# A change to a kernel

A Trainium2 kernel in raw Bass. Each change is traced through the code before it is run; then its result is given, and at the end why.

## The inputs

The reference program's inputs, by name, type and shape:

~~~text
x: float32 [8, 64, 128, 128]
L0_conv_ds_w3: float32 [4, 64, 64, 3, 3]
L0_conv_ds_b3: float32 [4, 64]
L0_conv_ds_w1: float32 [4, 64, 64]
L0_conv_ds_b1: float32 [4, 64]
L0_conv_kg_w1: float32 [8, 16]
L0_conv_kg_b1: float32 [8]
L0_conv_kg_w2: float32 [144, 8]
L0_conv_kg_b2: float32 [144]
L0_conv_lk_filter: float32 [16, 16, 13, 13]
L0_conv_fus_w: float32 [64, 64]
L0_conv_fus_b: float32 [64]
L0_conv_fin_w: float32 [64, 64]
L0_conv_fin_b: float32 [64]
L1_conv_w3: float32 [64, 64, 3, 3]
L1_conv_b3: float32 [64]
L1_conv_w5: float32 [64, 64, 5, 5]
L1_conv_b5: float32 [64]
L1_conv_wr: float32 [64, 10, 1, 1]
L1_conv_br: float32 [64]
~~~

## The kernel

This version passes the check below. Parts that the changes do not touch are left out, as marked.

~~~python
from contextlib import ExitStack
import numpy as np
import concourse.bass as bass
from concourse import mybir
F32 = mybir.dt.float32
F32R = mybir.dt.float32r
ALU = mybir.AluOpType
ACT = mybir.ActivationFunctionType
AX = mybir.AxisListType
P = 128
B, C, H, W = 8, 64, 128, 128
ATT = 16
# ... lines 13 to 16 left out
NPAIR = H // 2
# ... lines 18 to 21 left out
SIDE = {1: 64, 2: 32, 3: 16}
# ... lines 23 to 28 left out
class Steps:
    def __init__(self, sem, per_image):
        self.sem, self.per, self.n = sem, per_image, 0
    def start(self, image):
        self.base, self.n = self.per * image, 0
    def done(self, ins):
        ins.then_inc(self.sem, 1)
        self.n += 1
        assert self.n <= self.per
    def wait(self, eng):
        eng.wait_ge(self.sem, self.base + self.n)
    def at(self, eng, image, n):
        eng.wait_ge(self.sem, self.per * image + n)
def conv_kernel(nc, x, w3t, w1t, w1, b3, b1, kgw1t, kgb1, kgw2, kgb2, lkt, fus, fusb, fint, finb,
# ... lines 43 to 49 left out
    with ExitStack() as ctx:
        def sb(name, shape, dt=F32, stack=ctx):
            return stack.enter_context(nc.sbuf_tensor(name, shape, dt))
        spent = []
        def sem(name, stack=ctx):
# ... lines 55 to 68 left out
        gn0 = sb("gn0", [P, B, 2])
        gn1 = gn0
        mid = ctx.enter_context(ExitStack())
        def mb(name, shape, dt=F32):
            return sb(name, shape, dt, mid)
        lk_h = mb("lk_h", [P, NPB, NCB, P], F32R)
        lk_l = mb("lk_l", [P, NPB, NCB, P], F32R)
        lk_base = mb("lk_base", [P, ND, P])
        idt0_h = mb("idt0_h", [P, P], F32R)
        idt0_l = mb("idt0_l", [P, P], F32R)
        gar = mb("gar", [P, C])
        w1a = mb("w1a", [P, LEVELS, ATT])
        b1a = mb("b1a", [P, LEVELS])
# ... lines 82 to 88 stand in the diff
        cor_w = mb("cor_w", [P, 2, C])
        edge_b = mb("edge_b", [P, 256])
        tapm = mb("tapm", [P, ND * 8, 9])
        chm = mb("chm", [P, ATT])
        slm = mb("slm", [P, 8])
        gav = mb("gav", [P, P])
        bz = mb("bz", [P, 1])
        small = mb("small", [P, 64])
        dcoef = mb("dcoef", [P, ND * 8])
        dker = mb("dker", [P, ND * P])
        dtap = dker[:, 0:ND * 8 * 9].rearrange("p (m t) -> p m t", t=9)
        kerr = mb("kerr", [P, 4, 9])
        stat = mb("stat", [P, 16, 6])
        rsum = mb("rsum", [P, 4])
        pooled = mb("pooled", [ATT, 4])
        hdn = mb("hdn", [ATT // 2, 4])
# ... lines 105 to 108 left out
        def alone(eng):
            eng.sem_inc(passed, 1)
        with ExitStack() as st:
# ... lines 112 to 139 left out
            steps = Steps(sem("l1_s", st), 200)
# ... lines 141 to 159 left out
            with nc.Block() as block:
# ... lines 161 to 194 left out
                def _(act):
                    act.wait_ge(s_lks, 16 * 8)
                    for pb, dr, dc in pieces:
                        src = lks[:, 2 * pb - dr + 1, 3 - dc:16 - dc:4, :]
                        q = slot(dr, dc) * ATT
                        act.activation(lk_h[:, pb, :, q:q + ATT], src, ACT.Identity).then_inc(s_hi, 1)
                    for pb, dr, dc in pieces:
                        if pb in (2, 3, 4):
                            q, t = slot(dr, dc) * ATT, (pb - 2) * 2
                            act.activation(lk_base[:, t:t + 2, q:q + ATT], lks[:, 2 * pb - dr + 1, 3 - dc:16 - dc:4, :]
                                           [:, 1:3, :], ACT.Identity).then_inc(s_lo, 1)
                @block.vector
                def _(dve):
                    steps.start(0)
                    def step(ins):
                        steps.done(ins)
                        steps.wait(dve)
# ... lines 212 to 313 left out
        def dynamic_tiles(dve, steps, ker, hi, lo):
            steps.done(dve.tensor_tensor(dtap[:, :, :], tapm[:, :, :],
                                         ker.unsqueeze(1).to_broadcast([P, ND * 8, 9]), ALU.mult))
            steps.wait(dve)
            steps.done(dve.tensor_reduce(dcoef[:, :], dtap[:, :, :], AX.X, ALU.add))
            steps.wait(dve)
# ... lines 320 to 322 left out
            steps.wait(dve)
            steps.done(dve.tensor_tensor(dker[:, :], dker[:, :], lk_base[:, :, :].rearrange("p t m -> p (t m)"),
                                         ALU.add))
            steps.wait(dve)
            dk = dker[:, :].rearrange("p (b m) -> p b m", b=3)
            steps.done(dve.tensor_copy(hi, dk))
            steps.wait(dve)
            steps.done(dve.tensor_tensor(lo, dk, hi.bitcast(F32), ALU.subtract))
        DSTEPS = 6
        def group_stats_dve(dve, steps, averaged, rooted, image, entries, mean, rstd):
            mv, dm, tv, vv, sd = (small[:, 0:2], small[:, 2:3], small[:, 3:4], small[:, 4:5], small[:, 5:6])
# ... lines 334 to 336 left out
            steps.wait(dve)
            steps.done(dve.tensor_tensor(dm, mv[:, 0:1], mean, ALU.subtract))
            steps.wait(dve)
# ... lines 340 to 344 left out
            steps.wait(dve)
        GSTEPS = 6
# ... lines 347 to 354 left out
        def group_stats_act(act, steps, image, s_root):
            steps.at(act, image, 5)
            act.activation(small[:, 5:6], small[:, 4:5], ACT.Sqrt).then_inc(s_root, 1)
# ... lines 358 to 389 left out
        def chain_act(act, image, n, s_chain, s_hdn):
            act.wait_ge(s_chain, 3 * image + 2)
            act.activation(hdn[:, 0:n], ps_chain[0:ATT // 2, 8:8 + n], ACT.Gelu, bias=kb1[:, 0:1]).then_inc(s_hdn, 1)
# ... lines 393 to 400 left out
        fa_l = sb("fa_l", [P, 3, 240], F32R, stack=st1)
# ... lines 402 to 412 left out
        with ExitStack() as st:
# ... lines 414 to 424 left out
            rl = sb("rl1", [P, N1, S1 + 8], F32R, stack=st)
# ... lines 426 to 453 left out
            stats = Steps(s1("stats"), GSTEPS + 4)
# ... lines 455 to 460 left out
            qful, qfree = s1("qful"), s1("qfree")
            r_h = s1("r_h")
            r_l = s1("r_l")
# ... lines 464 to 477 left out
            with nc.Block() as block:
                @block.sync
                def _(sp):
# ... lines 481 to 483 left out
                    sp.sem_inc(qfree, 2)
                    sp.sem_inc(r_l, 2)
# ... lines 486 to 500 left out
                    def store(i):
                        sp.wait_ge(qfree, 2 + Q * (i + 1))
# ... lines 503 to 513 left out
                def _(pool):
# ... lines 515 to 529 left out
                    def body(i, last):
                        pool.wait_ge(n_l, NCH * (i + 1))
                        alone(pool)
                        for k in range(NCH):
                            pool.wait_ge(r_h, NCH * i + k + 1)
                            r = slice(8 * k, 8 * k + 8)
                            pool.tensor_tensor(rl[:, r, 2:2 + S1],
                                               rf[:, k % 2, :].rearrange("p (r c) -> p r c", c=S1),
                                               rh[:, r, 2:2 + S1].bitcast(F32), ALU.subtract).then_inc(r_l, 1)
                            for c in prep_at(k, last):
                                prep_chunk(i + 1, c)
                        pool.wait_ge(qfree, 2 + Q * i + QL)
# ... lines 542 to 566 left out
                def _(act):
                    def norm(i, k):
                        r0, r1 = pieces[k]
                        act.wait_ge(n_f, NCH * i + k + 1)
                        act.activation(nview(nh, r0, r1), pl1[:, r0:r1, :], ACT.Identity).then_inc(n_h, 1)
                    def body(i, last):
                        for k in range(NCH):
                            act.wait_ge(main, NCH * i + k + 1)
                            act.wait_ge(r_l, NCH * i + k + 1)
                            act.activation(rf[:, k % 2, :], ps_main[:, k % 2, :], ACT.Relu,
                                           bias=b3p[:, 1:2], accum_out=rs[:, k:k + 1]).then_inc(mfree, 1)
                        for hf in range(2):
# ... lines 579 to 581 left out
                            act.activation(fh[:, p0:p0 + NB1, 1:NQ1 + 2], ps[:, :, 0:NQ1 + 1], ACT.Identity,
                                           bias=b1a[:, 1:2]).then_inc(f_h, 1)
# ... lines 584 to 587 left out
                        act.activation(lh[:, :], ps_lk[:, :], ACT.Identity).then_inc(l_h, 1)
# ... lines 589 to 607 left out
                def _(dve):
# ... lines 609 to 613 left out
                    def prep_rest(i):
# ... lines 615 to 618 left out
                        group_stats_dve(dve, stats, lambda v: dve.wait_ge(avg, v), lambda v: dve.wait_ge(root, v),
# ... lines 620 to 623 left out
                        stats.wait(dve)
# ... lines 625 to 628 left out
                        stats.wait(dve)
# ... lines 630 to 635 left out
                    def plain(i, k):
                        u = k if k < 3 else QL
                        dve.wait_ge(qful, Q * i + u + 1)
                        dve.tensor_copy(z1[:, 8 * k:8 * k + 8, :].rearrange("p a b -> p (a b)"),
                                        ps_q[:, u % 2, :]).then_inc(qfree, 1)
                    def body(i, last):
# ... lines 642 to 677 left out
                        for p, (dr, dc) in enumerate(PIX):
# ... lines 679 to 682 left out
                            dve.tensor_tensor(v, v, ps_q[:, p % 2, 0:NB1 * NQ1].rearrange("p (n q) -> p n q", q=NQ1),
                                              ALU.add).then_inc(qfree, 1)
# ... lines 685 to 688 left out
                    dve.memset(fa_l[:, :, :].bitcast(F32), 0.0).then_inc(a_b, 1)
# ... lines 690 to 727 left out
                def _(pe):
                    def plain(i, k):
                        u = k if k < 3 else QL
                        pe.wait_ge(r_l, 2 + NCH * i + k + 1)
                        pe.wait_ge(qfree, Q * i + u + 1)
                        v = (slice(None), slice(8 * k, 8 * k + 8), slice(2, 2 + S1))
                        product(pe, ps_q[:, u % 2, :].rearrange("p (r c) -> p r c", c=S1), idt_h[:, 0, :],
                                idt_l[:, 0, :], rh[v], rl[v], True, True).then_inc(qful, 1)
                    def body(i, last):
# ... lines 737 to 748 left out
                        pe.wait_ge(r_l, 2 + NCH * (i + 1))
                        chain_pooled(pe, i, ((1, 1),), sums, chain)
                        pe.wait_ge(qfree, Q * i + QF + 2)
# ... lines 752 to 772 left out
                        for p, (dr, dc) in enumerate(PIX):
                            pe.wait_ge(qfree, Q * i + QY + p + 1)
# ... lines 775 to 789 left out
        G = 2
        NG = B // G
        with ExitStack() as st:
# ... lines 793 to 802 left out
            rl = {lv: sb(f"rl{lv}", [P, G, half[lv], SIDE[lv] + 8], F32R, stack=st) for lv in order}
# ... lines 804 to 842 left out
            r_h = s1("r_h")
            r_l = s1("r_l")
            qful, qfree = s1("qful"), s1("qfree")
# ... lines 846 to 861 left out
            with nc.Block() as block:
                @block.sync
                def _(sp):
                    sp.sem_inc(mfree, 2 * G)
                    sp.sem_inc(r_l, 2 * G)
                    sp.sem_inc(qfree, 2)
# ... lines 868 to 898 left out
                def _(pool):
# ... lines 900 to 909 left out
                    def body(g, last):
                        for k, (lv, j) in enumerate(items):
                            pool.wait_ge(r_h, NI1 * g + k + 1)
                            s, (b, c) = SIDE[lv], relus[k]
                            pool.tensor_tensor(rl[lv][:, j, :, 2:2 + s],
                                               rf[:, b, c].rearrange("p (r c) -> p r c", c=s),
                                               rh[lv][:, j, :, 2:2 + s].bitcast(F32), ALU.subtract).then_inc(r_l, 1)
# ... lines 917 to 920 left out
                        pool.wait_ge(qfree, 2 + Q * g + 4)
# ... lines 922 to 943 left out
                def _(act):
# ... lines 945 to 950 left out
                    def relu(g, k):
                        lv, j = items[k]
                        act.wait_ge(main, 3 * g + (1 if lv == 3 else 2 + j))
                        act.wait_ge(r_l, 2 * G + NI1 * g + rf_used[k])
                        b, c = relus[k]
                        src = ps_stat[:, c] if lv == 3 else ps_main[:, j, :]
                        act.activation(rf[:, b, c], src, ACT.Relu, bias=b3p[:, lv:lv + 1],
                                       accum_out=rsum[:, k:k + 1]).then_inc(mfree, 1)
                    def features(g, k):
                        lv = order[k]
                        n, q = NB[lv], NQ[lv]
                        for hf in range(2):
# ... lines 963 to 965 left out
                            act.activation(fh[lv][:, :, p0:p0 + n, 1:q + 2], ps[:, :, :, 0:q + 1], ACT.Identity,
                                           bias=b1a[:, lv:lv + 1]).then_inc(f_h, 1)
                    def filtered(g):
                        act.wait_ge(lk_f, g + 1)
                        for lv in order:
                            for hf in range(2):
                                act.activation(lh[:, hf, :, AT[lv]:AT[lv] + KB[lv]].rearrange(
                                    "p g (n q) -> p g n q", q=NQ[lv]), ps_lk[lv][:, :, NB[lv] * hf:NB[lv] * (hf + 1), :],
                                    ACT.Identity).then_inc(l_h, 1)
# ... lines 975 to 994 left out
                def _(dve):
# ... lines 996 to 1008 left out
                    def r_high(g, k):
# ... lines 1010 to 1012 left out
                        dve.tensor_copy(rh[lv][:, j, :, 2:2 + s],
                                        rf[:, b, c].rearrange("p (r c) -> p r c", c=s)).then_inc(r_h, 1)
                    def features(g, k):
                        lv = order[k]
                        n, q = NB[lv], NQ[lv]
                        for hf in range(2):
# ... lines 1019 to 1026 left out
                            ins.then_inc(qfree, 1)
                    def plain(g, k):
                        lv, j = items[k]
                        dve.wait_ge(qful, Q * g + QI + k + 1)
                        dve.tensor_copy(z[lv][:, g % 2, j, :, :].rearrange("p a b -> p (a b)"),
                                        ps_q[:, k % 2, 0:half[lv] * SIDE[lv]]).then_inc(qfree, 1)
# ... lines 1033 to 1040 left out
                    def add_attention(g, p):
                        dr, dc = PIX[p]
                        dve.wait_ge(qful, Q * g + QY + p + 1)
                        if p == 0:
                            dve.wait_ge(qfree, 2 + Q * g + QY)
# ... lines 1046 to 1050 left out
                        ins.then_inc(qfree, 1)
                    def upsample(g):
                        dve.wait_ge(qfree, 2 + Q * (g + 1))
# ... lines 1054 to 1058 left out
                    def body(g, prev):
# ... lines 1060 to 1085 left out
                        for k in made:
# ... lines 1087 to 1089 left out
                            dyn.wait(dve)
                    for k, lv in enumerate(order):
                        k2 = float((H // SIDE[lv]) ** 2)
                        dve.tensor_scalar(coefs[:, k, 0, :], gn0[:, :, 0], k2, None, ALU.mult).then_inc(cf_s, 1)
                        dve.tensor_scalar(coefs[:, k, 1, :], gn0[:, :, 1], 1.0 / k2, None, ALU.mult).then_inc(cf_s, 1)
# ... lines 1095 to 1103 left out
                def _(pe):
# ... lines 1105 to 1144 left out
                    def attention(g, p):
# ... lines 1146 to 1148 left out
                        pe.wait_ge(qfree, Q * g + QY + p + 1)
# ... lines 1150 to 1155 left out
                    def pointwise(g, k):
                        lv = order[k]
                        pe.wait_ge(r_l, 2 * G + NI1 * g + (G if k == 0 else NI1))
                        pe.wait_ge(qfree, Q * g + 2 * k + 2)
# ... lines 1160 to 1172 left out
                    def plain(g, k):
                        lv, j = items[k]
                        pe.wait_ge(qfree, Q * g + QI + k + 1)
# ... lines 1176 to 1213 left out
        NT = NPAIR // 8
        NS = 4
        with ExitStack() as st:
            def sa(name):
                return sem("pa_" + name, st)
# ... lines 1219 to 1221 left out
            fa_l = sb("fa0_l", [P, 4, P], F32R, stack=st)
# ... lines 1223 to 1231 left out
            cc = sb("cc0", [P, 512], stack=st)
            yt = sb("yt", [P, 8, W], stack=st)
            rf = sb("rf0", [P, 8, W], stack=st)
# ... lines 1235 to 1240 stand in the diff
            faf = sb("faf", [P, 4, P], stack=st)
            xp = x.rearrange("b c (p r) w -> b c p r w", r=2)
            ps_n1, ps_fa = ps_all[:, 0, :], ps_all[:, 5, :]
            xf = [sa(f"xf{k}") for k in range(NS)]
            xs_f = [sa(f"xs_f{k}") for k in range(NS)]
# ... lines 1246 to 1259 stand in the diff
                return last and t + k >= NT
            with nc.Block() as block:
                @block.sync
                def _(sp):
                    for sm, n in ((m_c, 1), (y_d, 2), (f_w, 1), (x_o, 2), (r_l, 1), (q_x, 4), (main, 6), (e_d, 8),
# ... lines 1265 to 1268 left out
                    def load_rows(i, t):
                        s = t % NS
                        sp.wait_ge(e_d, 2 * (NT * i + t) + 2)
                        alone(sp)
                        a, b = max(0, 8 * t - 1), min(NPAIR, 8 * t + 9)
# ... lines 1274 to 1285 left out
                    def store(i, t):
                        sp.wait_ge(x_o, 2 + 2 * (NT * i + t + 1))
                        alone(sp)
                        sp.dma_start(xs.ap()[i, :, 8 * t:8 * t + 8, :], xr[:, t % NS, :, :]).then_inc(x_st[t % NS], 16)
                    def turn(i, last):
# ... lines 1291 to 1296 left out
                        sp.wait_ge(f_w, 1 + NT * (i + 1))
# ... lines 1298 to 1315 left out
                def _(pool):
                    def add_z(i, t):
                        n, s = NT * i + t, t % NS
# ... lines 1319 to 1324 left out
                        v = xr[:, s, :, :].rearrange("p a (b c) -> p (a b) c", c=2)
                        zz = zr[:, s, :, :].rearrange("p a b -> p (a b)").unsqueeze(2)
                        pool.tensor_tensor(v, v, zz.to_broadcast([P, 512, 2]), ALU.add).then_inc(x_z, 1)
                    def pads():
# ... lines 1329 to 1335 stand in the diff
                        v = rl[:, :, :, :].rearrange("p s n c -> p (s n) c").bitcast(F32)
                        pool.memset(v[:, :, 0:2], 0.0).then_inc(w_z, 1)
                        pool.memset(v[:, :, 2 + W:], 0.0).then_inc(w_z, 1)
                        pool.memset(ft[:, :, :, :], 0.0).then_inc(w_z, 1)
                    def features_weights():
                        w_fa.start(0)
                        w_fa.done(pool.memset(faf[:, :, :], 0.0))
                        w_fa.wait(pool)
                        for dr, dc in PIX:
                            hp, q = par(dr), slot(dr, dc) * ATT
                            w_fa.done(pool.tensor_copy(faf[hp, dc, q:q + ATT], w1a[hp, 0, :]))
                            w_fa.wait(pool)
                        w_fa.done(pool.tensor_copy(fa_h[:, :, :], faf[:, :, :]))
                        w_fa.wait(pool)
                        w_fa.done(pool.tensor_tensor(fa_l[:, :, :], faf[:, :, :], fa_h[:, :, :].bitcast(F32),
                                                     ALU.subtract))
                        w_fa.wait(pool)
# ... lines 1353 to 1359 left out
                def _(act):
                    def pad_row(i, t):
                        hp, row = (par(1), 0) if t == 0 else (par(0), 8)
                        act.wait_ge(e_d, 2 * (NT * i + t) + 2)
                        alone(act)
                        act.activation(xw[hp, t % NS, row, :], zrow[hp, :], ACT.Identity,
                                       bias=gn0[hp, bass.ds(i, 1), 0]).then_inc(pad, 1)
                    def high(i, t):
# ... lines 1368 to 1370 left out
                        act.activation(vh[:, t % 2, 8:12, 1:1 + W], cr[:, :, :], ACT.Identity).then_inc(v_h, 1)
                        act.wait_ge(e_d, 8 + 2 * n + 2)
                        alone(act)
                        act.activation(vh[:, t % 2, 0:8, 1:1 + W], er[:, :, :], ACT.Identity,
                                       scale=gn0[:, bass.ds(i, 1), 1]).then_inc(v_h, 1)
                    def middle(i, t):
# ... lines 1377 to 1379 left out
                        act.activation(cc[:, :], ps_n1, ACT.Identity).then_inc(m_c, 1)
                    def relu(i, t):
                        n = NT * i + t
                        act.wait_ge(y_d, 2 + n + 1)
                        act.wait_ge(r_l, n + 1)
                        alone(act)
                        act.activation(rf[:, :, :], yt[:, :, :], ACT.Relu, bias=b3p[:, 0:1],
                                       accum_out=rs[:, bass.ds(i, 1), t]).then_inc(r_f, 1)
                        act.wait_ge(q_x, 2 * n + 2)
                        act.activation(rh[:, t % 2, :, 2:2 + W], yt[:, :, :], ACT.Relu,
                                       bias=b3p[:, 0:1]).then_inc(r_h, 1)
                    def phases(t, s):
                        return t[:, s, :, :, 1:33].rearrange("p d n q -> p n q d")
                    def high_phases(i, t):
                        n = NT * i + t
# ... lines 1395 to 1400 stand in the diff
                        if t == 0:
                            act.wait_ge(f_st, 16 * (i + 1))
                        v = ps_fa[:, 0:272].rearrange("p (n q) -> p n q", q=34)
                        r = slice(8 * t, 8 * t + 8)
                        for hp, u, q0 in ((slice(0, P), 0, 1), (slice(0, C), 1, 1), (slice(C, P), 1, 0),
                                          (slice(0, P), 2, 0), (slice(0, P), 3, 0)):
                            a = 4 * q0 + u - 1
                            ins = act.activation(ft[hp, u, r, q0:q0 + 8], v[hp, :, a:a + 29:4], ACT.Identity,
                                                 bias=b1a[hp, 0:1])
                        ins.then_inc(f_w, 1)
                    def turn(i, last):
                        for t in range(NT):
                            if not ends(last, t, 3) and (t + 3) % NT in (0, NT - 1):
                                pad_row(*later(i, t, 3))
                            if not ends(last, t, 1):
                                middle(*later(i, t, 1))
                            if not ends(last, t, 2):
                                high(*later(i, t, 2))
# ... lines 1419 to 1424 stand in the diff
                    high(0, 0)
                    high(0, 1)
# ... lines 1427 to 1432 stand in the diff
                @block.vector
                def _(dve):
                    def raw(i, t):
                        n, s = NT * i + t, t % NS
                        mean, rstd = gn0[:, bass.ds(i, 1), 0], gn0[:, bass.ds(i, 1), 1]
                        dve.wait_ge(xf[s], 32 * (2 * i + t // NS + 1))
                        if t in (0, NT - 1):
# ... lines 1440 to 1446 left out
                    def low(i, t):
                        n = NT * i + t
# ... lines 1449 to 1457 left out
                    def outputs(i, t):
# ... lines 1459 to 1462 left out
                        if not (isinstance(n, int) and n == 0):
                            dve.wait_ge(r_h, 2 * n)
# ... lines 1465 to 1468 left out
                    def r_low(i, t):
                        n = NT * i + t
                        dve.wait_ge(r_f, n + 1)
                        dve.wait_ge(r_h, 2 * n + 1)
                        dve.tensor_tensor(rl[:, t % 2, :, 2:2 + W], rf[:, :, :], rh[:, t % 2, :, 2:2 + W].bitcast(F32),
                                          ALU.subtract).then_inc(r_l, 1)
# ... lines 1475 to 1497 left out
                    w_t3.wait(dve)
# ... lines 1499 to 1504 left out
                    w_t3.wait(dve)
                    w_t3.done(dve.tensor_tensor(t3f[:, 1, :, :], t3f[:, 0, :, :], t3f[:, 2, :, :], ALU.add))
                    w_t3.wait(dve)
                    w_t3.done(dve.tensor_copy(t3_h[:, :, :, :], t3f[:, :, :, :]))
                    w_t3.wait(dve)
# ... lines 1510 to 1521 left out
                def _(pe):
# ... lines 1523 to 1538 left out
                    def pointwise(i, t):
                        n, s = NT * i + t, t % 2
                        pe.wait_ge(r_l, 1 + n + 1)
                        for h in range(2):
                            pe.wait_ge(x_o, 2 * n + h + 1)
                            v = (slice(None), s, slice(4 * h, 4 * h + 4), slice(2, 2 + W))
                            product(pe, ps_all[:, 6 + h, :].rearrange("p (a b) -> p a b", b=W), idt0_h[:, :],
                                    idt0_l[:, :], rh[v], rl[v], True, True).then_inc(q_x, 1)
# ... lines 1547 to 1557 stand in the diff
                            if not ends(last, t, 1):
                                conv3(*later(i, t, 1))
                            pointwise(i, t)
                    w_t3.at(pe, 0, NT3)
                    pe.wait_ge(w_z, NPD)
                    conv3(0, 0)
                    w_fa.at(pe, 0, NFA - 2)
# ... lines 1565 to 1567 left out
        QN = NPAIR * 8
        with ExitStack() as st:
            def sl(name):
                return sem("pl_" + name, st)
# ... lines 1572 to 1576 left out
            xq = sb("xq", [P, 2, 16, W], stack=st)
            ch = sb("ch", [P, 9, NPAIR + 6, 8], F32R, stack=st)
            cl = sb("cl", [P, 9, NPAIR + 6, 8], F32R, stack=st)
            fx = sb("fx", [P, 4, NPAIR + 6, 9], stack=st)
            ea = sb("ea", [P, 2, NPAIR + 6, 9], stack=st)
            eb = sb("eb", [P, 2, NPAIR + 6, 8], stack=st)
            rw = sb("rw", [P, 2, NPAIR + 6, 8], stack=st)
# ... lines 1584 to 1589 left out
            dynf = sb("dynf", [P, 3, 3, P], stack=st)
            rowf = sb("rowf", [P, W + 4], stack=st)
            colf = sb("colf", [P, 2, NPAIR + 2], stack=st)
            rowr = sb("rowr", [P, W], stack=st)
# ... lines 1594 to 1599 stand in the diff
            t_r = Steps(t_s, 1)
            NBS, NBG = 12, 11
            wf = xq[:, :, :, :].rearrange("p a b c -> p (a b c)")[:, 0:NCB * NPB * P].rearrange(
# ... lines 1603 to 1610 left out
            xp_f = sl("xp_f")
            e_d, r_d, v_h, v_l = sl("e_d"), sl("r_d"), sl("v_h"), sl("v_l")
            main, m_c, e_v, y_s = sl("main"), sl("m_c"), sl("e_v"), sl("y_s")
            dyn, d_h, d_l = Steps(sl("dyn"), 11), sl("d_h"), sl("d_l")
            l_h, l_l, qful, qfree, bn = sl("l_h"), sl("l_l"), sl("qful"), sl("qfree"), sl("bn")
            xq_f = [sl("xq_f0"), sl("xq_f1")]
            x_keep, x_kept, x_st = sl("x_keep"), sl("x_kept"), sl("x_st")
            stats = Steps(sl("stats"), GSTEPS + 2)
# ... lines 1619 to 1631 left out
            with nc.Block() as block:
                @block.sync
                def _(sp):
                    for sm, n in ((m_c, 1), (e_v, 1), (qful, 8), (qfree, NQB), (e_st, 16)):
                        sp.sem_inc(sm, n)
                    def load_f(n):
                        sp.dma_start(fx[:, :, 3:3 + NPAIR, :], fs.ap()[n]).then_inc(xp_f, 16)
                    def load_x(a, c):
                        sp.dma_start(xq[:, c % 2, :, :], xs.ap()[a, :, 16 * c:16 * c + 16, :]).then_inc(xq_f[c % 2], 16)
                    def store_x(a, c):
                        sp.wait_ge(x_kept, 4 * a + c + 1)
# ... lines 1643 to 1648 stand in the diff
                        alone(sp)
                        sp.wait_ge(v_l, 9 * n + 1)
                        alone(sp)
# ... lines 1652 to 1679 left out
                def _(pool):
                    pool.memset(fx[:, :, 0:3, :], 0.0).then_inc(b_p, 1)
                    pool.memset(fx[:, :, 3 + NPAIR:, :], 0.0).then_inc(b_p, 1)
# ... lines 1683 to 1686 left out
                    for dr, dc in PIX:
                        s = slot(dr, dc)
                        b_g.wait(pool)
                        b_g.done(pool.tensor_scalar(gf[:, dc, par(dr)], gar[:, :], slm[:, s:s + 1], None, ALU.mult))
                    b_g.wait(pool)
                    b_g.done(pool.tensor_copy(ga_h[:, :, :], gf))
                    b_g.wait(pool)
# ... lines 1694 to 1696 left out
                def _(act):
                    def high(n, k, first):
# ... lines 1699 to 1712 left out
                        act.activation(ch[:, k, :, :], src, ACT.Identity).then_inc(v_h, 1)
                    def copy(i, t):
                        act.wait_ge(main, 9 * i + 3 * t + 1)
                        act.wait_ge(e_v, 1 + 3 * i + t)
                        act.activation(cc[:, :], ps_all[:, 0, :], ACT.Identity).then_inc(m_c, 1)
                    def high_dynamic(n, t, first):
# ... lines 1719 to 1721 left out
                        if t == 0:
                            act.activation(w5_h[:, 1:4, 2:5, :], dynf[:, :, :, :], ACT.Identity).then_inc(d_h, 1)
                        else:
                            k = 0 if t == 1 else 4
                            act.activation(w5_h[:, k, 2:5, :], dynf[:, 0, :, :], ACT.Identity)
                            act.activation(lk_h[:, 2:5, t, :], dynf[:, 1, :, :], ACT.Identity).then_inc(d_h, 1)
                    def high_lk(a, c):
                        act.wait_ge(y_s, 2 * a + 2)
                        act.wait_ge(qful, 16 * a + 4 * c + 4)
# ... lines 1731 to 1736 stand in the diff
                            copy(a, 2)
                        if i is not None:
                            high(i, 8, isinstance(i, int) and i == 0)
# ... lines 1740 to 1744 left out
                        if s is not None:
                            stats.at(act, s, 5)
                            act.activation(small[:, 5:6], small[:, 4:5], ACT.Sqrt).then_inc(root, 1)
                        if i is not None:
                            copy(i, 0)
                        if n is not None:
                            high(n, 2, first)
# ... lines 1752 to 1757 stand in the diff
                        if a is not None:
                            high_lk(a, 2)
                        if n is not None:
# ... lines 1761 to 1779 stand in the diff
                    def raw(n, k):
                        m = 6 * n + 2 * (k // 3) + k % 3
                        if not (isinstance(m, int) and m < 3):
# ... lines 1783 to 1798 left out
                    def low(n, k):
# ... lines 1800 to 1808 left out
                    def dynamic_taps(n, first):
                        dyn.start(n)
                        if not first:
                            dyn.wait(dve)
# ... lines 1813 to 1815 left out
                        dyn.wait(dve)
                        dyn.done(dve.tensor_reduce(dcoef[:, :], dtap[:, :, :], AX.X, ALU.add))
                        dyn.wait(dve)
# ... lines 1819 to 1821 left out
                    def dynamic_sums(n, t, first):
                        d = dker[:, :].rearrange("p (b c m) -> p b c m", b=3, c=2)
                        base = lk_base[:, :, :].rearrange("p (b c) m -> p b c m", c=2)
                        if t == 0:
                            dyn.wait(dve)
# ... lines 1827 to 1873 left out
                    def add_attention(a, c):
                        dve.wait_ge(xq_f[c % 2], 16 * (2 * a + c // 2 + 1))
                        for dc in range(4):
                            dve.wait_ge(qful, 8 + 16 * a + 4 * c + dc + 1)
                            v = xq[:, c % 2, :, dc::4]
# ... lines 1879 to 1887 stand in the diff
                        dve.tensor_copy(colr[:, :, 16 * c:16 * c + 16].rearrange("p s n -> p n s"),
                                        xq[:, c % 2, :, 0:W:W - 1]).then_inc(x_kept, 1)
                    mv, dm, tv, vv, sd = (small[:, 0:2], small[:, 2:3], small[:, 3:4], small[:, 4:5], small[:, 5:6])
                    def collect(s):
# ... lines 1892 to 1898 stand in the diff
                        alone(dve)
                        stats.done(dve.tensor_copy(mean, ps_gs[:, 0:1]))
                        stats.wait(dve)
                        alone(dve)
                        stats.done(dve.tensor_tensor(dm, mv[:, 0:1], mean, ALU.subtract))
                        stats.wait(dve)
                        stats.done(dve.scalar_tensor_tensor(tv, dm, dm, mv[:, 1:2], ALU.mult, ALU.add))
                    def variance(s):
                        dve.wait_ge(avg, 2 * s + 2)
                        stats.done(dve.tensor_scalar(vv, ps_gs[:, 1:2], EPS, None, ALU.add))
                    def border(s):
                        dve.wait_ge(root, s + 1)
                        alone(dve)
                        stats.done(dve.reciprocal(gn1[:, bass.ds(s, 1), 1], sd))
                        stats.wait(dve)
                        alone(dve)
                        dve.tensor_copy(ms[:, :], gn1[:, bass.ds(s, 1), :].rearrange("p a b -> p (a b)")).then_inc(m_ms, 1)
# ... lines 1916 to 1932 left out
                    def period(i, a, s, n):
# ... lines 1934 to 1987 left out
                        if n is not None:
                            dynamic_sums(n, 1, first)
                            low(n, 5)
                            low_dynamic(n, 1)
                            low(n, 6)
# ... lines 1993 to 1996 left out
                            dynamic_sums(n, 2, first)
                        if a is not None:
                            add_attention(a, 3)
# ... lines 2000 to 2005 stand in the diff
                    for cb in range(NCB):
                        b_s.done(dve.tensor_tensor(wf[:, cb, :, :], lk_h[:, :, cb, :].bitcast(F32),
                                                   lk_l[:, :, cb, :].bitcast(F32), ALU.add))
                    chain_pooled_dve(dve, 0, ((0, B),), t_p, t_c)
                    b_s.wait(dve)
# ... lines 2011 to 2013 left out
                    b_s.wait(dve)
# ... lines 2015 to 2018 left out
                    b_s.wait(dve)
# ... lines 2020 to 2028 left out
                    b_s.wait(dve)
# ... lines 2030 to 2034 left out
                def _(pe):
# ... lines 2036 to 2053 left out
                    def attention(a, c):
                        pe.wait_ge(l_l, 4 * a + c + 1)
                        for dc in range(4):
                            pe.wait_ge(qfree, 16 * a + 4 * c + dc + 1)
# ... lines 2058 to 2106 left out
        with ExitStack() as st:
# ... lines 2108 to 2145 left out
            with nc.Block() as block:
# ... lines 2147 to 2197 left out
                def _(act):
                    def norm(i, v):
                        act.wait_ge(xf[v], 16 * (i + 1))
                        act.wait_ge(v_f, 10 + 5 * (NV * i + v - 1))
                        for edge_v, row in ((0, 0), (NV - 1, 4 * GR + 1)):
                            if v == edge_v:
                                act.activation(yn[:, v % 2, row, 2:2 + W], zrow[:, :], ACT.Identity).then_inc(y_n, 1)
# ... lines 2205 to 2207 left out
                        act.activation(yn[:, v % 2, a + o:b + o, 2:2 + W], xw[:, v, a + o:b + o, :], ACT.Identity,
                                       bias=neg[:, bass.ds(i, 1)]).then_inc(y_n, 1)
                    def high(i, v, n, first=False):
# ... lines 2211 to 2214 left out
                        act.activation(vh[:, v % 2, n, :, :].rearrange("p a b -> p (a b)"),
                                       rt[:, n, :, :].rearrange("p a b -> p (a b)"), ACT.Identity,
                                       scale=gn1[:, bass.ds(i, 1), 1]).then_inc(v_h, 1)
# ... lines 2218 to 2235 left out
                    def weight_high(n):
                        u_s.at(act, 0, U_READY[ORDER[n]])
                        act.activation(u_h[:, ORDER[n], :, :].rearrange("p a b -> p (a b)"), uf[:, n, :],
                                       ACT.Identity).then_inc(u_hi, 1)
# ... lines 2240 to 2255 left out
                def _(dve):
# ... lines 2257 to 2286 left out
                    def low(i, v, c):
# ... lines 2288 to 2369 left out
                    def weights(c):
                        def step(ins):
                            u_s.done(ins)
                            u_s.wait(dve)
# ... lines 2374 to 2449 left out
    for dr, dc in PIX:
# ... lines 2451 to 2494 left out
~~~

## The check

Each version is built for the chip and then run in the instruction-level simulator with its race detector on. The run must end, and the outputs must be finite and agree with the reference within bounds. A version can fail by a data race, a semaphore race, a deadlock, NaN or inf, wrong values, a read of memory that it has not written, or a refusal by the build. The simulator fills memory that was never written with NaN and refuses most reads of bytes that still belong to an earlier tile.

## Change 1, to the kernel above

~~~diff
--- before.py
+++ after.py
@@ -82,7 +82,8 @@
         b3p = mb("b3p", [P, LEVELS])
         kg1 = mb("kg1", [ATT, ATT // 2])
         kb1 = mb("kb1", [ATT // 2, 1])
-        kg2 = mb("kg2", [ATT // 2, 9, P])
+        kg2a = mb("kg2", [P, 9, P])
+        kg2 = kg2a[0:ATT // 2, :, :]
         kb2 = mb("kb2", [P, 9])
         row_w = mb("row_w", [P, 5, C])
         col_w = mb("col_w", [P, 2, 3, P])
@@ -1235,6 +1236,7 @@
             rh = sb("rh0", [P, 2, 8, W + 8], F32R, stack=st)
             rl = sb("rl0", [P, 2, 8, W + 8], F32R, stack=st)
             rp_h = sb("rp_h", [P, 2, 4, 8, 36], F32R, stack=st)
+            rp_l = sb("rp_l", [P, 2, 2, 8, 36], F32R, stack=st)
             ft = sb("ft", [P, 4, NPAIR, 9], stack=st)
             s3 = sb("s3", [P, 4, 3, C], stack=st)
             t3f = sb("t3f", [P, 3, 3, P], stack=st)
@@ -1246,14 +1248,14 @@
             pad, e_d = sa("pad"), sa("e_d")
             v_h, v_l = sa("v_h"), sa("v_l")
             main, m_c, y_d = sa("main"), sa("m_c"), sa("y_d")
-            r_f, r_h, r_l = sa("r_f"), sa("r_h"), sa("r_l")
+            r_f, r_h, r_l, r_p = sa("r_f"), sa("r_h"), sa("r_l"), sa("r_p")
             q_f, q_x = sa("q_f"), sa("q_x")
             f_w, f_st = sa("f_w"), sa("f_st")
             z_a, x_z, x_o = sa("z_a"), sa("x_z"), sa("x_o")
             x_st = [sa(f"x_st{k}") for k in range(NS)]
             w_z, w_ld, w_fa = sa("w_z"), sa("w_ld"), Steps(sa("w_fa"), 40)
             w_t3 = Steps(sa("w_t3"), 10)
-            NT3, NFA, NPD = 7, 13, 8
+            NT3, NFA, NPD = 7, 13, 10
             def later(i, t, k):
                 return (i, t + k) if t + k < NT else (i + 1, t + k - NT)
             def ends(last, t, k):
@@ -1329,7 +1331,7 @@
                         pool.memset(zrow[:, :], 0.0).then_inc(w_z, 1)
                         for t in (vh, vl):
                             pool.memset(t[:, :, :, 0:W + 2:W + 1].bitcast(F32), 0.0).then_inc(w_z, 1)
-                        for t in (rp_h,):
+                        for t in (rp_h, rp_l):
                             v = t[:, :, :, :, :].rearrange("p s d n q -> p (s d n) q").bitcast(F32)
                             pool.memset(v[:, :, 0:1], 0.0).then_inc(w_z, 1)
                             pool.memset(v[:, :, 33:36], 0.0).then_inc(w_z, 1)
@@ -1395,6 +1397,12 @@
                         act.wait_ge(q_f, 2 + n - 1)
                         act.activation(phases(rp_h, t % 2), yt[:, :, :].rearrange("p n (q d) -> p n q d", d=4), ACT.Relu,
                                        bias=b3p[:, 0:1]).then_inc(r_h, 1)
+                    def low_phases(i, t):
+                        n = NT * i + t
+                        act.wait_ge(r_l, 1 + n + 1)
+                        v = rl[:, t % 2, :, 2:2 + W].bitcast(F32).rearrange("p n (q d) -> p n q d", d=4)[:, :, :, 0:2]
+                        act.activation(rp_l[:, t % 2, :, :, 1:33].rearrange("p d n q -> p n q d"), v,
+                                       ACT.Identity).then_inc(r_p, 1)
                     def features(i, t):
                         n = NT * i + t
                         act.wait_ge(q_f, 2 + n + 1)
@@ -1419,6 +1427,7 @@
                             if not ends(last, t, 1):
                                 relu(*later(i, t, 1))
                                 high_phases(*later(i, t, 1))
+                                low_phases(*later(i, t, 1))
                             features(i, t)
                     act.wait_ge(w_z, NPD)
                     pad_row(0, 0)
@@ -1427,6 +1436,7 @@
                     middle(0, 0)
                     relu(0, 0)
                     high_phases(0, 0)
+                    low_phases(0, 0)
                     with act.Fori(0, B - 1) as i:
                         turn(i, False)
                     turn(B - 1, True)
@@ -1547,11 +1557,14 @@
                         pe.wait_ge(f_w, n + 1)
                         pe.wait_ge(r_h, 2 * n + 2)
                         for dc in range(4):
+                            if dc == 2:
+                                pe.wait_ge(r_p, n + 1)
                             q0 = dc // 2
                             v = (slice(None), s, (dc + 2) % 4, slice(None), slice(q0, q0 + 34))
                             u = (slice(None), s, slice(None), slice(dc, dc + 133, 4))
+                            low = rl[u] if dc < 2 else rp_l[v]
                             mm = product(pe, ps_fa[:, 0:272].rearrange("p (n q) -> p n q", q=34), fa_h[:, dc, :],
-                                         fa_l[:, dc, :], rp_h[v], rl[u], dc == 0, dc == 3)
+                                         fa_l[:, dc, :], rp_h[v], low, dc == 0, dc == 3)
                         mm.then_inc(q_f, 1)
                     def turn(i, last):
                         for t in range(NT):
@@ -1594,6 +1607,12 @@
             colr = sb("colr", [P, 2, NPAIR], stack=st)
             edge = sb("edge", [P, 256], stack=st)
             ms = sb("ms", [P, 2], stack=st)
+            nm0 = sb("nm0", [P, B], stack=st)
+            sx = sb("sx", [P, 8], stack=st)
+            sq = sb("sq", [P, 8], stack=st)
+            void = kg2a[:, :, :].rearrange("p a b -> p (a b)")[:, 0:8 * W]
+            mo = Steps(sl("mo"), 6)
+            nm_s = sl("nm_s")
             b_p, b_w, b_h, b_g = sl("b_p"), sl("b_w"), sl("b_h"), Steps(sl("b_g"), 20)
             b_s = Steps(sl("b_s"), 40)
             t_s, t_h, t_k, t_p, t_c = sl("t_s"), sl("t_h"), sl("t_k"), sl("t_p"), sl("t_c")
@@ -1643,6 +1662,8 @@
                         alone(sp)
                         sp.dma_start(xs.ap()[a, :, 16 * c:16 * c + 16, :], xq[:, c % 2, :, :]).then_inc(x_st, 16)
                         sp.wait_ge(x_st, 16 * (4 * a + c + 1))
+                        alone(sp)
+                        sp.wait_ge(bn, 4 * (4 * a + c + 1))
                         alone(sp)
                     def features(n):
                         sp.wait_ge(r_d, 6 * n + 2)
@@ -1731,6 +1752,17 @@
                         act.activation(lh[:, c % 2, :].rearrange("p (m s) -> p m s", s=4),
                                        y4[:, :, 128 * c:128 * c + 128].rearrange("p s m -> p m s"),
                                        ACT.Identity).then_inc(l_h, 1)
+                    def moments(a, c):
+                        act.wait_ge(qfree, 4 + 16 * a + 4 * c + 4)
+                        for h in range(2):
+                            v = xq[:, c % 2, 8 * h:8 * h + 8, :].rearrange("p a b -> p (a b)")
+                            k = 2 * c + h
+                            act.wait_ge(bn, 16 * a + 2 * k)
+                            act.activation(void, v, ACT.Identity, accum_out=sx[:, k:k + 1]).then_inc(bn, 1)
+                            act.wait_ge(bn, 16 * a + 2 * k + 1)
+                            alone(act)
+                            act.activation(void, v, ACT.Square, bias=nm0[:, bass.ds(a, 1)],
+                                           accum_out=sq[:, k:k + 1]).then_inc(bn, 1)
                     def period(i, a, s, n):
                         first = i is None
                         if a is not None:
@@ -1752,6 +1784,7 @@
                             high_dynamic(n, 0, first)
                         if a is not None:
                             high_lk(a, 1)
+                            moments(a, 0)
                         if n is not None:
                             high(n, 3, first)
                             high(n, 4, first)
@@ -1761,19 +1794,27 @@
                             high(n, 5, first)
                         if a is not None:
                             high_lk(a, 3)
+                            moments(a, 1)
                         if i is not None:
                             copy(i, 1)
                         if n is not None:
                             high_dynamic(n, 1, first)
                             high(n, 6, first)
+                        if a is not None:
+                            moments(a, 2)
+                        if n is not None:
                             high(n, 7, first)
                             high_dynamic(n, 2, first)
+                        if a is not None:
+                            moments(a, 3)
                     chain_act(act, 0, B, t_c, t_h)
                     for k in range(5):
                         act.wait_ge(b_w, k + 1)
                         act.activation(w5_h[:, k, :, :], w5f[k], ACT.Identity).then_inc(b_h, 1)
                         act.activation(dbase[:, k, :, :], w5f[k][:, 2:5, :], ACT.Identity).then_inc(b_h, 1)
                     act.wait_ge(b_p, 4)
+                    act.wait_ge(nm_s, 1)
+                    act.wait_ge(t_c, 3)
                     schedule(act, period)
                 @block.vector
                 def _(dve):
@@ -1879,9 +1920,6 @@
                             dve.tensor_tensor(v, v, ps_all[:, 3 + dc, :].rearrange("p (n q) -> p n q", q=32),
                                               ALU.add).then_inc(qfree, 1)
                         dve.wait_ge(qfree, 4 + 16 * a + 4 * c + 4)
-                        for e in range(4):
-                            dve.bn_stats(stat[:, 4 * c + e, :], xq[:, c % 2, 4 * e:4 * e + 4, :].rearrange(
-                                "p a b -> p (a b)")).then_inc(bn, 1)
                         if c in (0, 3):
                             hp, pair = (par(0), 0) if c == 0 else (par(1), 15)
                             dve.tensor_copy(rowr[hp, :], xq[hp, c % 2, pair, :]).then_inc(x_keep, 1)
@@ -1892,7 +1930,21 @@
                         dve.wait_ge(bn, 16 * (s + 1))
                         alone(dve)
                         stats.start(s)
-                        stats.done(dve.bn_aggr(mv, stat[:, :, :].rearrange("p a b -> p (a b)")))
+                        mo.start(s)
+                        one = 1.0 / (NPAIR * W)
+                        tx, tq, dd = small[:, 6:7], small[:, 7:8], small[:, 8:9]
+                        mo.done(dve.tensor_reduce(tx, sx[:, :], AX.X, ALU.add))
+                        mo.done(dve.tensor_reduce(tq, sq[:, :], AX.X, ALU.add))
+                        mo.wait(dve)
+                        mo.done(dve.tensor_scalar(mv[:, 0:1], tx, one, None, ALU.mult))
+                        mo.wait(dve)
+                        alone(dve)
+                        mo.done(dve.tensor_tensor(dd, mv[:, 0:1], nm0[:, bass.ds(s, 1)], ALU.add))
+                        mo.wait(dve)
+                        alone(dve)
+                        mo.done(dve.tensor_tensor(dd, dd, dd, ALU.mult))
+                        mo.wait(dve)
+                        stats.done(dve.scalar_tensor_tensor(mv[:, 1:2], tq, one, dd, ALU.mult, ALU.subtract))
                     def spread(s):
                         mean = gn1[:, bass.ds(s, 1), 0]
                         dve.wait_ge(avg, 2 * s + 1)
@@ -2000,6 +2052,7 @@
                         if n is not None:
                             low(n, 7)
                             low_dynamic(n, 2)
+                    dve.tensor_scalar(nm0[:, :], gn0[:, :, 0], -1.0, None, ALU.mult).then_inc(nm_s, 1)
                     t_r.start(0)
                     t_r.done(dve.tensor_reduce(rsum[:, 0:B], rs[:, :, :], AX.X, ALU.add))
                     b_s.start(0)
~~~

### Trace

1. Diff by hunk.
 - `kg2a` [P, 9, P], with `kg2` a view of partitions 0 to 7.
 - `rp_l` [P, 2, 2, 8, 36] in the first of the two phases that the diff changes.
 - New semaphore `r_p`; `NPD` goes from 8 to 10.
 - The pad loop covers `rp_l`.
 - ScalarE gains `low_phases`, called in `turn` and in the prologue.
 - TensorE `features` waits on `r_p` and takes `rp_l` for dc 2 and 3.
 - Second of these phases: `nm0`, `sx`, `sq`, `void` over `kg2a`, `mo = Steps(sl("mo"), 6)`, `nm_s`.
 - `store_x` waits on `bn`.
 - ScalarE gains `moments` and waits on `nm_s` and `t_c`.
 - VectorE loses four `bn_stats` per chunk; `collect` computes the moments from `sx` and `sq`.
 - `nm0` is written at the start of the VectorE stream.

2. `kg2a`. The Bass tensor reserves its bytes on all 128 partitions whatever its first dimension, so 9*128*4 = 4608 B per partition is the same as before. `void` takes 1024 of 1152 columns. The last reader of `kg2` should be the chain matmul; `chain_act` uses `3 * image + 2` for its middle wait, so three increments belong to one chain, and `act.wait_ge(t_c, 3)` puts the first `void` write after the third. The matmul's own line is left out.

3. `rp_l` pads. `for t in (rp_h, rp_l)` adds one pair of memsets, columns 0 and 33:36, two increments of `w_z`. 8 + 2 = 10 equals `NPD`. Columns 1:33 are written by `low_phases`, so all 36 columns have a writer.

4. Values of `rp_l`. In `rl`, data starts at column 2. For dc = 2, `slice(2, 135, 4)` gives pixel 4j, which is phase 0 at column 1+j; `(2+2)%4 = 0` and `q0 = 1` name that. For dc = 3 it is phase 1. j = 32 and 33 fall on columns 33 and 34, zero in `rp_l`, as they were pads in `rl`. Only phases 0 and 1 are indexed, and two exist.

5. Order around `rp_l`. `r_l` is primed by 1, so `1 + n + 1` means `r_low(n)` has finished. Is a slot rewritten while TensorE reads it? Before `low_phases(n)`, `high_phases(n)` waits for `q_f` at `2 + n - 1`; with `q_f` evidently primed by 2 (that line is left out) this is features n-2, the previous user of slot t%2. The read waits on `r_p` at n+1, one increment per call. For the new ScalarE read of `rl`, the next writer is `r_low(n+2)`, which waits for `r_h` at 2(n+2)+1, incremented by `relu(n+2)`, a later instruction of the same engine. The Trainium skill states ScalarE's queue is strict FIFO; in addition `high_phases(n+2)`, through `q_f`, follows features n, which needed `r_p`. That last wait is not in front of the `r_h` at 2(n+2)+1 in question, but `relu(n+2)` waits for `q_x` at 2n+6: primed 4, this is pointwise n. TensorE's turn appears to issue features before pointwise, with the exact call line left out. No fault is visible there.

6. Could the first changed phase stall? `low_phases(0)` waits for `r_low(0)`, which needs `r_f` 1 and `r_h` 1, both from `relu(0)`, issued earlier on ScalarE. No cycle shows in the printed lines; VectorE's `turn` is left out.

7. `moments` and `bn`. Per image: four chunks, two halves, two increments = 16, the same as four chunks of four `bn_stats`. For k = 2c+h the waits are 16a+2k and 16a+2k+1; with a = 0, k = 0 they are 0 and 1, with k = 7 they are 14 and 15, and the last increment gives 16. Each is met by the instruction just before it, so `void` is never written by two instructions at once. `collect(s)` waits for 16(s+1), which matches. `nm0` is written before `nm_s` reaches 1, and ScalarE waits for that. `qfree` at `4 + 16a + 4c + 4` follows the fourth add of the chunk, so `xq` holds finished values.

8. `xq` reuse. `store_x` waits for `bn` at 4(4a+c+1), which is both halves of that chunk, so the next load into the slot follows the reads. `moments(a, 0)` comes after `high_lk(a, 1)`, and `moments(a, 1)` after `high_lk(a, 3)`, whose `qful` at 16a+16 (primed 8) needs attention chunk 1 only. This does not depend on chunk 2 of `xq`.

9. `collect`. Operands: `small` columns 6 to 8 lie inside 64 columns, and `mv` is columns 0:2. Sum/N is the mean; the `Square` sum about the `gn0` mean m0, divided by N, less (mean - m0) squared, is the variance. The formula is sound.

10. Counts of `mo`. `Steps(sl("mo"), 6)` makes `start(image)` set `base = 6 * image`. The `mo.done` calls in one `collect` are: `tx` (1), `tq` (2), `mv[:, 0:1]` (3), `dd` add (4), `dd` mult (5). The sixth result is signalled by `stats.done(dve.scalar_tensor_tensor(...))`, not by `mo`. The name `mo` is new in this diff and is used nowhere else in it. So each image adds 5, while the base grows by 6.

11. Run by hand. s = 0: base 0, waits for 2, 3, 4, 5, all met; `mo` ends at 5. s = 1: base 6; the two reductions bring it to 7, and `mo.wait(dve)` asks for 6 + 2 = 8. Is there any other increment? None: the next `mo.done` sits behind that wait on VectorE's own stream. The `assert self.n <= self.per` holds with 5 <= 6, so the builder does not object. Other reused counters need an exact total, since `base` is `per * image`; a one-shot `start(0)` such as `w_fa` tolerates slack, but `mo` is started for every image, with B = 8.

12. Consequence. VectorE stops in `collect(1)`. `stats` for image 1 never advances, so ScalarE stops at `stats.at(act, 1, 5)`, and the other engines then run out of work.

13. Remaining place: `sx` rewritten by `moments` of a later image. ScalarE's period waits for `stats.at(act, s, 5)` before `moments(a, 0)`, and step 1 of `stats` follows both reductions; that holds if s is a-1, which the left-out schedule decides.

14. Weighing. Space for `rp_l` (2*2*8*36*4 = 4608 B) cannot be totalled. The orderings in the first changed phase close on printed lines or have an omitted partner. The `mo` shortfall is certain on every schedule once a second image is normalised, so the forecast is a hang there.

Verdict before the run: it deadlocks (chance of passing: 3 in 100).

### Result

The version deadlocked.

~~~text
DeadlockException: Deadlock detected!
simulate(): machine quiescent with 10 timeline(s) still parked — deadlock:
  Core 0: DVE waits for an instruction of its own.
  The program has branches, so an instruction said to be still to come may never run.
  Core 0: DVE is stuck at I-9369 (TensorScalarPtr, kernel.py:1939): pl_mo (Sem127) is 7 and must be >= 8. DVE I-9362 (TensorReduce, kernel.py:1936) adds 1 on each pass of its loop, and DVE is stuck in that loop at I-9369; 24 more instructions would add to it.
  Core 0: SP is stuck at I-8034 (EventSemaphore, just before kernel.py:1663): pl_x_kept (Sem162) is 8 and must be >= 9. DVE I-9535 (TensorCopy, kernel.py:1926) adds 1 on each pass of its loop, and DVE is stuck in that loop at I-9369; 15 more instructions would add to it.
  Core 0: PE is stuck at I-10751 (Matmult, kernel.py:350): pl_stats (Sem160) is 8 and must be >= 9. DVE I-9387 (TensorScalarPtr, kernel.py:1947) adds 1 on each pass of its loop, and DVE is stuck in that loop at I-9369; 39 more instructions would add to it.
  Core 0: ACT is stuck at I-8534 (RegisterAlu, just before kernel.py:1734): pl_r_d (Sem113) is 24 and must be >= 25. DVE I-9322 (TensorTensor, kernel.py:1832) adds 1 on each pass of its loop, and DVE is stuck in that loop at I-9369; 12 more instructions would add to it.
  ... the rest is left out
~~~

## Trying a fix

Steps 10 and 11 already found it: `pl_mo` is 7 and must be >= 8 is image 1's base of 6 plus 2, against 5 increments from image 0 plus 2 reductions, with DVE stuck in `collect`. The line at fault is `mo = Steps(sl("mo"), 6)`; the period must be 5.

~~~diff
--- before.py
+++ after.py
@@ -1612,5 +1612,5 @@
             sq = sb("sq", [P, 8], stack=st)
             void = kg2a[:, :, :].rearrange("p a b -> p (a b)")[:, 0:8 * W]
-            mo = Steps(sl("mo"), 6)
+            mo = Steps(sl("mo"), 5)
             nm_s = sl("nm_s")
             b_p, b_w, b_h, b_g = sl("b_p"), sl("b_w"), sl("b_h"), Steps(sl("b_g"), 20)
~~~

With 5 the base of image s equals the 5s increments made before it, so all four waits of each `collect` are met by increments already issued, and `self.n <= self.per` holds at 5. No space or instruction is added. The risk is a second fault hidden by the stop, above all `sx` or `sq` rewritten before `collect` reads them, or the `bn` wait of `store_x` in the last periods; the printed order makes both unlikely. Chance of passing: 88 in 100.

The patched version passed the check.

The run confirms that each `collect` now finds its counter at the base it expects, through the last image; it was not run on a chip. The patch cures the fault, adds no wait and gives up no part of the change. The forecast's "the printed order makes both unlikely" leaned partly on the left-out schedule: the printed lines do not fix which image `collect` handles while `moments` runs. The pass reports neither fault.

## Why change 1 failed

The code gives the rule: in a counter restarted for every image, `per` must equal the `done` calls of one image, because `start` takes its base from `per * image` and not from what was really signalled. An instruction signalled through `stats.done(...)` counts for `stats` only.

Before the change this block was one `bn_aggr`, counted by `stats` alone, so no second stride had to match. A chip would hang too, since the wait can never be met; this was not run on one.

The trace in hindsight. The forecast was right. Steps 10 and 11 decided it, and both hold.

Step 12 is false in "ScalarE stops at `stats.at(act, 1, 5)`": the message has ACT waiting for `pl_r_d`, and it is PE that waits on `pl_stats`.

Step 5 leaned on the left-out priming of `q_f`, and it is false in "TensorE's turn appears to issue features before pointwise, with the exact call line left out". Old lines 1539 to 1560 are all printed: the feature products, which steps 1 and 5 call TensorE's `features`, are the tail of `pointwise`, after its `q_x` increments, so `q_x` at 2n+6 does not show that they have ended. What puts them before `relu(n+2)` is ScalarE's own `features(n)`, which stands ahead of it in the printed turn and waits for `q_f` at `2 + n + 1`.

Steps 6 and 13 leaned on left-out schedules, and step 2 on the left-out chain matmul. The patched version, which differs only in the constant, shows that the check raises nothing there.

To carry over. When a change adds a step counter whose base is a per-image constant times the image, count the `done` calls of one image and compare them with that constant exactly, then run the second image; an upper-bound assert does not catch a constant that is too large.
